# A change to a kernel

A Trainium2 kernel in raw Bass. Each change is traced through the code before it is run; then its result is given, and at the end why.

## The inputs

The reference program's inputs, by name, type and shape:

~~~text
r_dense_features: float32 [2048, 128]
ids: int32 [2048, 26]
tbl_0: float32 [1250, 128]
tbl_1: float32 [12500, 128]
tbl_2: float32 [1250, 128]
tbl_3: float32 [1250, 128]
tbl_4: float32 [125000, 128]
tbl_5: float32 [1250, 128]
tbl_6: float32 [1000, 128]
tbl_7: float32 [1000, 128]
tbl_8: float32 [1250, 128]
tbl_9: float32 [1000, 128]
tbl_10: float32 [12500, 128]
tbl_11: float32 [12500, 128]
tbl_12: float32 [1000, 128]
tbl_13: float32 [1250, 128]
tbl_14: float32 [1000, 128]
tbl_15: float32 [1000, 128]
tbl_16: float32 [1250, 128]
tbl_17: float32 [1000, 128]
tbl_18: float32 [1000, 128]
tbl_19: float32 [1250, 128]
tbl_20: float32 [1000, 128]
tbl_21: float32 [1000, 128]
tbl_22: float32 [12500, 128]
tbl_23: float32 [1250, 128]
tbl_24: float32 [12500, 128]
tbl_25: float32 [12500, 128]
W_top1: float32 [479, 512]
b_top1: float32 [512]
W_top2: float32 [512, 256]
b_top2: float32 [256]
W_top3: float32 [256, 1]
~~~

## The kernel

This version passes the check below.

~~~python
import concourse.bass as bass
from concourse import mybir
from contextlib import ExitStack
BATCH = 2048
DIM = 128
TABLE_ROWS = [1250, 12500, 1250, 1250, 125000, 1250, 1000, 1000, 1250, 1000, 12500, 12500, 1000,
              1250, 1000, 1000, 1250, 1000, 1000, 1250, 1000, 1000, 12500, 1250, 12500, 12500]
N_TABLES = len(TABLE_ROWS)
FEATURES = N_TABLES + 1
HIDDEN1 = 512
HIDDEN2 = 256
TILE = 128
N_TILES = BATCH // TILE
SLOTS = 2
GROUPS = N_TILES // SLOTS
GCOLS = SLOTS * TILE
N_ONEHOT = 7
SMALL = min(TABLE_ROWS)
ONEHOT_TABLES = [f for f in range(N_TABLES) if TABLE_ROWS[f] == SMALL][:N_ONEHOT]
GATHERED_TABLES = [f for f in range(N_TABLES) if f not in ONEHOT_TABLES]
N_GATHERED = len(GATHERED_TABLES)
TABLE_ORDER = GATHERED_TABLES + ONEHOT_TABLES
SPLIT = N_GATHERED + 1
OH_ROWS = 8
OH_PARTS = SMALL // OH_ROWS
OH_PER_BANK = 512 // GCOLS
OH_BANKS = -(-N_ONEHOT // OH_PER_BANK)
PER_BANK = 512 // TILE
T_BATCHES = -(-SPLIT // PER_BANK)
T_USES = OH_BANKS + SLOTS * T_BATCHES
assert T_USES % 2 == 0
ROWS = 32
PACK = 128 // ROWS
GMM = TILE // PACK
CHUNK = 8
CHUNKS = GMM // CHUNK
PAIR_G = FEATURES - 1
PAIRS = FEATURES * (FEATURES - 1) // 2
PAIR_KT = -(-PAIRS // 128)
KT1 = PAIR_KT + 1
M1 = HIDDEN1 // 128
M2 = HIDDEN2 // 128
UNIT = OH_ROWS * DIM
W1_UNITS = KT1 * HIDDEN1 // UNIT
UNITS = N_ONEHOT + W1_UNITS + M1 * HIDDEN2 // UNIT
STAGES = PAIR_G * GCOLS // UNIT
def pair_moves():
    moves, row = [], 0
    for f in range(FEATURES - 1):
        g = f
        while g < PAIR_G:
            n = min(PAIR_G - g, 128 - row % 128)
            moves.append((f, g, n, row // 128, row % 128))
            g += n
            row += n
    return moves
MOVES = pair_moves()
def w1_rows():
    place = [0] + [f + 1 for f in TABLE_ORDER]
    start = [f * (2 * FEATURES - f - 1) // 2 for f in range(FEATURES)]
    rows = []
    for i in range(FEATURES):
        for j in range(i + 1, FEATURES):
            f, g = sorted((place[i], place[j]))
            rows.append(start[f] + g - f - 1)
    unused = [0] * (PAIR_KT * 128 - PAIRS)
    return rows + unused + list(range(PAIRS, PAIRS + DIM))
def copies_before(n, bank):
    return (n + 1 - bank) // 2
def build(nc, dense, dense_t, ids, tables, w1, b1, w2, b2, w3, out):
    fp32 = mybir.dt.float32
    fp32r = mybir.dt.float32r
    i32 = mybir.dt.int32
    ALU = mybir.AluOpType
    ACT = mybir.ActivationFunctionType
    dense_v = dense.rearrange("(p t) d -> p t d", t=N_TILES)
    ids_v = ids.rearrange("(p t) f -> p (t f)", t=N_TILES)
    out_v = out.rearrange("(p t) o -> p (t o)", t=N_TILES)
    ctx = ExitStack()
    with ctx:
        def sb(name, shape, dt=fp32):
            return ctx.enter_context(nc.sbuf_tensor(name, shape, dt))
        def pb(name, shape):
            return ctx.enter_context(nc.psum_tensor(name, shape, fp32))
        def sem(name):
            return ctx.enter_context(nc.semaphore(name))
        ids_all = sb("ids_all", [128, N_TILES * N_TABLES], i32)
        ids_tile = sb("ids_tile", [128, SLOTS, N_GATHERED], i32)
        ids_cast = sb("ids_cast", [128, SLOTS, N_ONEHOT], fp32r)
        emb = sb("emb", [128, SLOTS, N_GATHERED, DIM])
        dns = sb("dns", [128, SLOTS, DIM])
        featT = sb("featT", [128, SLOTS, TILE, ROWS])
        gram_all = sb("gram", [128, PAIR_G * GCOLS])
        gram = gram_all[0:PAIR_G, :].rearrange("f (g n) -> f g n", g=PAIR_G)
        stage = gram_all[:, 0:STAGES * UNIT].rearrange("p (i n) -> p i n", i=STAGES)
        table_high = sb("table_high", [OH_PARTS, N_ONEHOT, OH_ROWS * DIM], fp32r)
        table_low = sb("table_low", [OH_PARTS, N_ONEHOT, OH_ROWS * DIM], fp32r)
        row_id_int = sb("row_id_int", [128, OH_ROWS], i32)
        row_id = sb("row_id", [128, OH_ROWS])
        onehot = sb("onehot", [128, 2, OH_ROWS, GCOLS], fp32r)
        x1 = sb("x1", [128, KT1, GCOLS])
        x1_high = sb("x1_high", [128, KT1, GCOLS], fp32r)
        x1_low = sb("x1_low", [128, KT1, GCOLS], fp32r)
        h1 = sb("h1", [128, 2, GCOLS])
        h1_high = sb("h1_high", [128, M1, GCOLS], fp32r)
        h1_low = sb("h1_low", [128, M1, GCOLS], fp32r)
        h2 = sb("h2", [128, M2, GCOLS])
        y = sb("y", [128, N_TILES])
        w1_high = sb("w1_high", [128, KT1, HIDDEN1], fp32r)
        w1_low = sb("w1_low", [128, KT1, HIDDEN1], fp32r)
        w2_high = sb("w2_high", [128, M1, HIDDEN2], fp32r)
        w2_low = sb("w2_low", [128, M1, HIDDEN2], fp32r)
        w3_sb = sb("w3_sb", [128, M2])
        b1_sb = sb("b1_sb", [128, M1])
        b2_sb = sb("b2_sb", [128, M2])
        ident = sb("ident", [128, 128])
        ident_r = sb("ident_r", [128, 128], fp32r)
        ps_t = [pb(f"ps_t{i}", [128, PER_BANK * TILE]) for i in range(2)]
        ps_g = [pb(f"ps_g{i}", [128, CHUNK, 128]) for i in range(2)]
        ps_m = [pb(f"ps_m{i}", [128, 512]) for i in range(2)]
        ids_loaded = sem("ids_loaded")
        ids_copied = sem("ids_copied")
        pool_passed = sem("pool_passed")
        sp_passed = sem("sp_passed")
        gathered = [sem(f"gathered{b}") for b in range(SLOTS)]
        dense_loaded = [sem(f"dense_loaded{b}") for b in range(SLOTS)]
        biases_loaded = sem("biases_loaded")
        ident_ready = sem("ident_ready")
        pads_zeroed = sem("pads_zeroed")
        row_ids_made = sem("row_ids_made")
        setup_done = sem("setup_done")
        unit_loaded = [sem(f"unit_loaded{i}") for i in range(UNITS)]
        unit_high = sem("unit_high")
        unit_low = sem("unit_low")
        ids_casted = sem("ids_casted")
        ids_spread = sem("ids_spread")
        onehot_made = sem("onehot_made")
        onehot_used = sem("onehot_used")
        transposed = sem("transposed")
        bank_copied = [sem(f"bank_copied{i}") for i in range(2)]
        gram_made = sem("gram_made")
        gram_copied = sem("gram_copied")
        pairs_packed = sem("pairs_packed")
        dense_packed = sem("dense_packed")
        x1_high_made = sem("x1_high_made")
        x1_low_made = sem("x1_low_made")
        h1_made = sem("h1_made")
        h1_copied = sem("h1_copied")
        h1_low_made = sem("h1_low_made")
        h2_made = sem("h2_made")
        h2_copied = sem("h2_copied")
        y_made = sem("y_made")
        y_copied = sem("y_copied")
        out_stored = sem("out_stored")
        def features(f, n):
            return featT[:, :, :, f:f + n].rearrange("d b s f -> d f b s")
        def transposed_batch(b, i):
            n = OH_BANKS + b * T_BATCHES + i
            k = min(PER_BANK, SPLIT - i * PER_BANK)
            src = ps_t[n % 2][:, 0:k * TILE].rearrange("d (f s) -> d f s", f=k)
            return n, src, features(i * PER_BANK, k)[:, :, b, :]
        x1_tiles = [(128, 0, PAIR_KT - 1), (PAIRS - (PAIR_KT - 1) * 128, PAIR_KT - 1, PAIR_KT), (128, PAIR_KT, KT1)]
        w1_half = KT1 // W1_UNITS
        def unit(u):
            if u < N_ONEHOT:
                src = tables[ONEHOT_TABLES[u]].rearrange("(p k) d -> p k d", k=OH_ROWS)
                return src, table_high[:, u, :], table_low[:, u, :]
            if u < N_ONEHOT + W1_UNITS:
                k = (u - N_ONEHOT) * w1_half
                src = w1.rearrange("(k p) n -> p k n", p=128)[:, k:k + w1_half, :]
                return src, w1_high[:, k:k + w1_half, :], w1_low[:, k:k + w1_half, :]
            return w2.rearrange("(k p) n -> p k n", p=128), w2_high[:, :, :], w2_low[:, :, :]
        def staged(u, like):
            room = stage[0:like.shape[0], u % STAGES, :]
            return room if len(like.shape) == 2 else room.rearrange("p (k n) -> p k n", k=like.shape[1])
        block = ctx.enter_context(nc.Block())
        @block.sync
        def _(sp):
            def load_dense(t, b):
                sp.dma_start(dns[:, b, :], dense_v[:, bass.ds(t, 1), :]).then_inc(dense_loaded[b], 16)
            def pack_x1(q, first=False):
                if not first:
                    sp.wait_ge(x1_high_made, q)
                    sp.sem_inc(sp_passed)
                    sp.wait_ge(x1_low_made, q)
                    sp.sem_inc(sp_passed)
                sp.dma_start(x1[:, PAIR_KT, :], dense_t[:, bass.ds(q * GCOLS, GCOLS)]).then_inc(dense_packed, 16)
                sp.wait_ge(gram_copied, SLOTS * CHUNKS * (q + 1))
                sp.sem_inc(sp_passed)
                for f, g, n, kt, row in MOVES:
                    sp.dma_start(x1[row:row + n, kt, :], gram[f:f + 1, g:g + n, :]).then_inc(pairs_packed, 16)
            def next_dense(q):
                for b in range(SLOTS):
                    sp.wait_ge(transposed, T_BATCHES * (SLOTS * q + b + 1))
                    sp.sem_inc(sp_passed)
                    load_dense(SLOTS * (q + 1) + b, b)
            def load_unit(u):
                src, high, _ = unit(u)
                sp.dma_start(staged(u, src), src).then_inc(unit_loaded[u], 16)
            sp.dma_start(ids_all[:, :], ids_v).then_inc(ids_loaded, 16)
            for b in range(SLOTS):
                load_dense(b, b)
            for u in range(UNITS):
                if u >= STAGES:
                    sp.wait_ge(unit_high, u - STAGES + 1)
                    sp.wait_ge(unit_low, u - STAGES + 1)
                load_unit(u)
            next_dense(0)
            sp.wait_ge(setup_done, 4)
            pack_x1(0, first=True)
            with sp.Fori(1, GROUPS - 1) as q:
                next_dense(q)
                pack_x1(q)
            pack_x1(GROUPS - 1)
            sp.wait_ge(y_copied, GROUPS)
            sp.dma_start(out_v, y[:, :]).then_inc(out_stored, 16)
            sp.wait_ge(out_stored, 16)
        @block.gpsimd
        def _(pool):
            pool.memset(ident[:, :], 0.0).then_inc(ident_ready, 1)
            pool.wait_ge(ident_ready, 1)
            pool.affine_select(out=ident[:, :], in_=ident[:, :], compare_op=ALU.not_equal, fill=1.0,
                               base=0, pattern=[[-1, 128]], channel_multiplier=1).then_inc(ident_ready, 1)
            pool.iota(row_id_int[:, :], pattern=[[1, OH_ROWS]], base=0, channel_multiplier=OH_ROWS).then_inc(row_ids_made, 1)
            def gather(q, b, first=False):
                t = SLOTS * q + b
                if not first:
                    pool.wait_ge(transposed, T_BATCHES * (t - SLOTS + 1))
                    pool.sem_inc(pool_passed)
                pool.tensor_copy(ids_tile[:, b, :], ids_all[:, bass.ds(t * N_TABLES, N_GATHERED)]).then_inc(ids_copied, 1)
                pool.wait_ge(ids_copied, t + 1)
                pool.sem_inc(pool_passed)
                for f in range(N_GATHERED):
                    pool.indirect_dma_start(
                        out=emb[:, b, f, :], out_offset=None, in_=tables[GATHERED_TABLES[f]][:, :],
                        in_offset=bass.IndirectOffsetOnAxis(ap=ids_tile[:, b, f:f + 1], axis=0),
                    ).then_inc(gathered[b], 16)
            pool.wait_ge(ids_loaded, 16)
            for b in range(SLOTS):
                gather(0, b, first=True)
            with pool.Fori(1, GROUPS) as q:
                for b in range(SLOTS):
                    gather(q, b)
        @block.tensor
        def _(pe):
            def spread_ids(i):
                for b in range(SLOTS):
                    last = nc.tensor.matmul(ps_m[i % 2][:, b * TILE:(b + 1) * TILE],
                                            ids_cast[:, b, i:i + 1].to_broadcast([128, 128]), ident_r[:, :],
                                            start=True, stop=True)
                last.then_inc(ids_spread, 1)
            def spread_first_ids(q):
                pe.wait_ge(ids_casted, q + 1)
                for i in range(2):
                    spread_ids(i)
            def bank_free(q, n):
                pe.wait_ge(bank_copied[n % 2], T_USES // 2 * q + n // 2)
            def onehot_products(q, first=False):
                for i in range(N_ONEHOT):
                    j, k = i // OH_PER_BANK, i % OH_PER_BANK
                    pe.wait_ge(onehot_made, N_ONEHOT * q + i + 1)
                    if first:
                        pe.wait_ge(unit_high, i + 1)
                        pe.wait_ge(unit_low, i + 1)
                    if k == 0 and not (first and j < 2):
                        bank_free(q, j)
                    for r in range(OH_ROWS):
                        for part in (table_high, table_low):
                            last = nc.tensor.matmul(
                                ps_t[j % 2][:, k * GCOLS:(k + 1) * GCOLS], part[:, i, r * DIM:(r + 1) * DIM],
                                onehot[0:OH_PARTS, i % 2, r, :], start=(r == 0 and part is table_high),
                                stop=(r == OH_ROWS - 1 and part is table_low))
                    last.then_inc(onehot_used, 1)
                    if i + 2 < N_ONEHOT:
                        spread_ids(i + 2)
            def transposes(q, b):
                pe.wait_ge(gathered[b], 16 * N_GATHERED * (q + 1))
                pe.wait_ge(dense_loaded[b], 16 * (q + 1))
                for i in range(T_BATCHES):
                    n = OH_BANKS + b * T_BATCHES + i
                    bank_free(q, n)
                    for k in range(min(PER_BANK, SPLIT - i * PER_BANK)):
                        f = i * PER_BANK + k
                        src = dns[:, b, :] if f == 0 else emb[:, b, f - 1, :]
                        last = nc.tensor.transpose(ps_t[n % 2][:, k * TILE:(k + 1) * TILE], src, ident[:, :])
                    last.then_inc(transposed, 1)
            def features_ready(q, b):
                for bank in range(2):
                    n = copies_before(OH_BANKS + T_BATCHES * (b + 1), bank)
                    pe.wait_ge(bank_copied[bank], T_USES // 2 * q + n)
            def gram_chunk(q, b, c, first=False):
                n = b * CHUNKS + c
                if not (first and n < 2):
                    pe.wait_ge(gram_copied, SLOTS * CHUNKS * q + n - 1)
                for k in range(CHUNK):
                    s = (c * CHUNK + k) * PACK
                    last = nc.tensor.matmul(ps_g[n % 2][:, k, 0:PACK * PAIR_G], featT[:, b, s:s + PACK, :],
                                            featT[:, b, s:s + PACK, 1:FEATURES], start=True, stop=True)
                last.then_inc(gram_made, 1)
            def split_products(out, w_high, w_low, x_high, x_low, first, final):
                nc.tensor.matmul(out, w_high, x_high, start=first, stop=False)
                nc.tensor.matmul(out, w_high, x_low, start=False, stop=False)
                return nc.tensor.matmul(out, w_low, x_high, start=False, stop=final)
            def layer1(q):
                pe.wait_ge(x1_high_made, q + 1)
                pe.wait_ge(x1_low_made, q + 1)
                for m in range(M1):
                    if m >= 2:
                        pe.wait_ge(h1_copied, M1 * q + m - 1)
                    for kt in range(KT1):
                        n = min(128, PAIRS - kt * 128) if kt < PAIR_KT else 128
                        cols = slice(m * 128, (m + 1) * 128)
                        last = split_products(ps_m[m % 2][:, 0:GCOLS], w1_high[0:n, kt, cols], w1_low[0:n, kt, cols],
                                              x1_high[0:n, kt, :], x1_low[0:n, kt, :], kt == 0, kt == KT1 - 1)
                    last.then_inc(h1_made, 1)
            def layer2(q):
                pe.wait_ge(h1_copied, M1 * (q + 1))
                pe.wait_ge(h1_low_made, M1 * (q + 1))
                for m in range(M2):
                    for kt in range(M1):
                        cols = slice(m * 128, (m + 1) * 128)
                        last = split_products(ps_m[m % 2][:, 0:GCOLS], w2_high[:, kt, cols], w2_low[:, kt, cols],
                                              h1_high[:, kt, :], h1_low[:, kt, :], kt == 0, kt == M1 - 1)
                    last.then_inc(h2_made, 1)
            def layer3(q):
                pe.wait_ge(h2_copied, M2 * (q + 1))
                for b in range(SLOTS):
                    for kt in range(M2):
                        last = nc.tensor.matmul(ps_t[0][:, b:b + 1], h2[:, kt, b * TILE:(b + 1) * TILE],
                                                w3_sb[:, kt:kt + 1], start=(kt == 0), stop=(kt == M2 - 1))
                last.then_inc(y_made, 1)
            pe.wait_ge(ident_ready, 2)
            pe.wait_ge(setup_done, 3)
            spread_first_ids(0)
            onehot_products(0, first=True)
            transposes(0, 0)
            features_ready(0, 0)
            for c in range(CHUNKS):
                gram_chunk(0, 0, c, first=True)
            transposes(0, 1)
            features_ready(0, 1)
            gram_chunk(0, 1, 0)
            spread_first_ids(1)
            for c in range(1, CHUNKS):
                gram_chunk(0, 1, c)
            pe.wait_ge(unit_high, UNITS)
            pe.wait_ge(unit_low, UNITS)
            with pe.Fori(1, GROUPS - 1) as q:
                onehot_products(q)
                transposes(q, 0)
                features_ready(q, 0)
                for c in range(CHUNKS):
                    gram_chunk(q, 0, c)
                layer1(q - 1)
                transposes(q, 1)
                layer2(q - 1)
                features_ready(q, 1)
                gram_chunk(q, 1, 0)
                layer3(q - 1)
                spread_first_ids(q + 1)
                for c in range(1, CHUNKS):
                    gram_chunk(q, 1, c)
                pe.wait_ge(y_copied, q)
            q = GROUPS - 1
            onehot_products(q)
            transposes(q, 0)
            features_ready(q, 0)
            for c in range(CHUNKS):
                gram_chunk(q, 0, c)
            layer1(q - 1)
            transposes(q, 1)
            layer2(q - 1)
            features_ready(q, 1)
            gram_chunk(q, 1, 0)
            layer3(q - 1)
            for c in range(1, CHUNKS):
                gram_chunk(q, 1, c)
            layer1(q)
            layer2(q)
            pe.wait_ge(y_copied, q)
            layer3(q)
        @block.vector
        def _(dve):
            def cast_ids(q):
                src = ids_all[:, bass.ds(q * SLOTS * N_TABLES, SLOTS * N_TABLES)].rearrange("p (b f) -> p b f", b=SLOTS)
                nc.vector.tensor_copy(ids_cast[:, :, :], src[:, :, N_GATHERED:N_TABLES]).then_inc(ids_casted, 1)
            def make_onehot(q, i):
                dve.wait_ge(ids_spread, N_ONEHOT * q + i + 1)
                if i >= 2:
                    dve.wait_ge(onehot_used, N_ONEHOT * q + i - 1)
                elif not (isinstance(q, int) and q == 0):
                    dve.wait_ge(onehot_used, N_ONEHOT * (q - 1) + (N_ONEHOT - 1 - i) // 2 * 2 + i + 1)
                nc.vector.tensor_tensor(
                    onehot[:, i % 2, :, :], ps_m[i % 2][:, 0:GCOLS].unsqueeze(1).to_broadcast([128, OH_ROWS, GCOLS]),
                    row_id[:, :].unsqueeze(2).to_broadcast([128, OH_ROWS, GCOLS]), ALU.is_equal).then_inc(onehot_made, 1)
            def copy_transposes(q, b, i):
                n, src, dst = transposed_batch(b, i)
                if n % 2 == 0:
                    dve.wait_ge(transposed, SLOTS * T_BATCHES * q + b * T_BATCHES + i + 1)
                    nc.vector.tensor_copy(dst, src).then_inc(bank_copied[0], 1)
            def split_x1(q):
                dve.wait_ge(x1_high_made, q + 1)
                for p, k0, k1 in x1_tiles:
                    last = nc.vector.tensor_sub(x1_low[0:p, k0:k1, :], x1[0:p, k0:k1, :],
                                                x1_high[0:p, k0:k1, :].bitcast(fp32))
                last.then_inc(x1_low_made, 1)
            def split_h1(q, m):
                dve.wait_ge(h1_copied, M1 * q + m + 1)
                nc.vector.tensor_sub(h1_low[:, m, :], h1[:, m % 2, :],
                                     h1_high[:, m, :].bitcast(fp32)).then_inc(h1_low_made, 1)
            def group(q, mlp=True, following=True):
                for i in range(2, N_ONEHOT):
                    make_onehot(q, i)
                if following:
                    cast_ids(q + 1)
                for i in range(T_BATCHES):
                    copy_transposes(q, 0, i)
                if mlp:
                    split_x1(q - 1)
                    for m in range(M1 - 1):
                        split_h1(q - 1, m)
                for i in range(T_BATCHES):
                    copy_transposes(q, 1, i)
                    if i == 1 and mlp:
                        split_h1(q - 1, M1 - 1)
                if following:
                    for i in range(2):
                        make_onehot(q + 1, i)
            nc.vector.memset(featT[:, :, :, FEATURES:ROWS], 0.0).then_inc(setup_done, 1)
            dve.wait_ge(row_ids_made, 1)
            nc.vector.tensor_copy(row_id[:, :], row_id_int[:, :]).then_inc(setup_done, 1)
            dve.wait_ge(ident_ready, 2)
            nc.vector.tensor_copy(ident_r[:, :], ident[:, :]).then_inc(setup_done, 1)
            nc.vector.memset(x1[:, PAIR_KT - 1, :], 0.0).then_inc(setup_done, 1)
            dve.wait_ge(ids_loaded, 16)
            dve.wait_ge(setup_done, 4)
            cast_ids(0)
            for i in range(2):
                make_onehot(0, i)
            for u in range(UNITS):
                dve.wait_ge(unit_high, u + 1)
                _, high, low = unit(u)
                nc.vector.tensor_sub(low, staged(u, low), high.bitcast(fp32)).then_inc(unit_low, 1)
            group(0, mlp=False)
            with dve.Fori(1, GROUPS - 1) as q:
                group(q)
            group(GROUPS - 1, following=False)
            split_x1(GROUPS - 1)
            for m in range(M1):
                split_h1(GROUPS - 1, m)
        @block.scalar
        def _(act):
            with nc.allow_non_contiguous_dma(reason="768 bias values, once"):
                act.dma_start(b1_sb[:, :], b1.rearrange("(m p) -> p m", p=128)).then_inc(biases_loaded, 16)
                act.dma_start(b2_sb[:, :], b2.rearrange("(m p) -> p m", p=128)).then_inc(biases_loaded, 16)
                act.dma_start(w3_sb[:, :], w3.rearrange("(m p) o -> p (m o)", p=128)).then_inc(biases_loaded, 16)
            for u in range(UNITS):
                act.wait_ge(unit_loaded[u], 16)
                _, high, _ = unit(u)
                nc.scalar.activation(high, staged(u, high), ACT.Copy).then_inc(unit_high, 1)
            def copy_products(q):
                for j in range(OH_BANKS):
                    k = min(OH_PER_BANK, N_ONEHOT - OH_PER_BANK * j)
                    act.wait_ge(onehot_used, N_ONEHOT * q + OH_PER_BANK * j + k)
                    nc.scalar.activation(
                        features(SPLIT + OH_PER_BANK * j, k),
                        ps_t[j % 2][:, 0:k * GCOLS].rearrange("d (f b s) -> d f b s", f=k, b=SLOTS),
                        ACT.Copy).then_inc(bank_copied[j % 2], 1)
            def copy_transposes(q, b):
                for i in range(T_BATCHES):
                    n, src, dst = transposed_batch(b, i)
                    if n % 2 == 1:
                        act.wait_ge(transposed, SLOTS * T_BATCHES * q + b * T_BATCHES + i + 1)
                        nc.scalar.activation(dst, src, ACT.Copy).then_inc(bank_copied[1], 1)
            def copy_gram(q, b, c):
                n = b * CHUNKS + c
                act.wait_ge(gram_made, SLOTS * CHUNKS * q + n + 1)
                cols = gram[:, :, b * TILE + c * CHUNK * PACK:b * TILE + (c + 1) * CHUNK * PACK]
                cols = cols.rearrange("f g (k s) -> f s k g", s=PACK)
                for s in range(PACK):
                    last = nc.scalar.activation(
                        cols[:, s, :, :], ps_g[n % 2][s * ROWS:s * ROWS + PAIR_G, :, s * PAIR_G:(s + 1) * PAIR_G],
                        ACT.Copy)
                last.then_inc(gram_copied, 1)
            def split_x1(q):
                act.wait_ge(dense_packed, 16 * (q + 1))
                act.wait_ge(pairs_packed, 16 * len(MOVES) * (q + 1))
                for p, k0, k1 in x1_tiles:
                    last = nc.scalar.activation(x1_high[0:p, k0:k1, :], x1[0:p, k0:k1, :], ACT.Copy)
                last.then_inc(x1_high_made, 1)
            def relu1(q, first=False):
                for m in range(M1):
                    act.wait_ge(h1_made, M1 * q + m + 1)
                    if not (first and m < 2):
                        act.wait_ge(h1_low_made, M1 * q + m - 1)
                    nc.scalar.activation(h1[:, m % 2, :], ps_m[m % 2][:, 0:GCOLS], ACT.Relu, bias=b1_sb[:, m:m + 1])
                    nc.scalar.activation(h1_high[:, m, :], ps_m[m % 2][:, 0:GCOLS], ACT.Relu,
                                         bias=b1_sb[:, m:m + 1]).then_inc(h1_copied, 1)
            def relu2(q):
                for m in range(M2):
                    act.wait_ge(h2_made, M2 * q + m + 1)
                    nc.scalar.activation(h2[:, m, :], ps_m[m % 2][:, 0:GCOLS], ACT.Relu,
                                         bias=b2_sb[:, m:m + 1]).then_inc(h2_copied, 1)
            def copy_scores(q):
                act.wait_ge(y_made, q + 1)
                nc.scalar.activation(y[:, bass.ds(q * SLOTS, SLOTS)], ps_t[0][:, 0:SLOTS], ACT.Copy).then_inc(y_copied, 1)
            def group(q, mlp=True, first_mlp=False):
                copy_products(q)
                copy_transposes(q, 0)
                for c in range(CHUNKS):
                    if mlp and c == 0:
                        split_x1(q - 1)
                    copy_gram(q, 0, c)
                if mlp:
                    relu1(q - 1, first=first_mlp)
                copy_transposes(q, 1)
                if mlp:
                    relu2(q - 1)
                copy_gram(q, 1, 0)
                if mlp:
                    copy_scores(q - 1)
                for c in range(1, CHUNKS):
                    copy_gram(q, 1, c)
            act.wait_ge(unit_low, UNITS)
            group(0, mlp=False)
            act.wait_ge(biases_loaded, 48)
            group(1, first_mlp=True)
            with act.Fori(2, GROUPS) as q:
                group(q)
            split_x1(GROUPS - 1)
            relu1(GROUPS - 1)
            relu2(GROUPS - 1)
            copy_scores(GROUPS - 1)
def kernel(**inputs):
    import numpy as _np
    import concourse.bacc as _bacc
    from concourse import mybir as _mybir
    from concourse.bass_utils import run_bass_kernel_spmd as _run
    nc = _bacc.Bacc("TRN2", target_bir_lowering=False, num_devices=1)
    by_tile = _np.asarray(inputs["r_dense_features"]).reshape(TILE, N_TILES, DIM).transpose(2, 1, 0)
    inputs["dense_t"] = by_tile.reshape(DIM, BATCH)
    names = ["r_dense_features", "dense_t", "ids"] + [f"tbl_{f}" for f in range(N_TABLES)]
    names += ["W_top1", "b_top1", "W_top2", "b_top2", "W_top3"]
    arrays, args = {}, {}
    for name in names:
        a = inputs[name]
        if name == "ids":
            a = a[:, TABLE_ORDER]
        if name == "W_top1":
            a = a[w1_rows()]
        a = _np.ascontiguousarray(a)
        arrays[f"in_{name}_dram"] = a
        args[name] = nc.dram_tensor(f"in_{name}_dram", a.shape, _mybir.dt.from_np(a.dtype), kind="ExternalInput").ap()
    out = nc.dram_tensor("out_0_dram", (BATCH, 1), _mybir.dt.float32, kind="ExternalOutput").ap()
    build(nc, args["r_dense_features"], args["dense_t"], args["ids"], [args[f"tbl_{f}"] for f in range(N_TABLES)], args["W_top1"],
          args["b_top1"], args["W_top2"], args["b_top2"], args["W_top3"], out)
    r = _run(nc, [arrays], core_ids=[0])
    return r.results[0]["out_0_dram"]
~~~

## The check

Each version is built for the chip and then run in the instruction-level simulator with its race detector on. The run must end, and the outputs must be finite and agree with the reference within bounds. A version can fail by a data race, a semaphore race, a deadlock, NaN or inf, wrong values, a read of memory that it has not written, or a refusal by the build. The simulator fills memory that was never written with NaN and refuses most reads of bytes that still belong to an earlier tile.

## Change 1, to the kernel above

~~~diff
--- before.py
+++ after.py
@@ -14,7 +14,7 @@
 SLOTS = 2
 GROUPS = N_TILES // SLOTS
 GCOLS = SLOTS * TILE
-N_ONEHOT = 7
+N_ONEHOT = 6
 SMALL = min(TABLE_ROWS)
 ONEHOT_TABLES = [f for f in range(N_TABLES) if TABLE_ROWS[f] == SMALL][:N_ONEHOT]
 GATHERED_TABLES = [f for f in range(N_TABLES) if f not in ONEHOT_TABLES]
@@ -27,8 +27,7 @@
 OH_BANKS = -(-N_ONEHOT // OH_PER_BANK)
 PER_BANK = 512 // TILE
 T_BATCHES = -(-SPLIT // PER_BANK)
-T_USES = OH_BANKS + SLOTS * T_BATCHES
-assert T_USES % 2 == 0
+BANK_USES = [OH_BANKS + (T_BATCHES + 1) // 2, T_BATCHES + T_BATCHES // 2]
 ROWS = 32
 PACK = 128 // ROWS
 GMM = TILE // PACK
@@ -65,8 +64,12 @@
             rows.append(start[f] + g - f - 1)
     unused = [0] * (PAIR_KT * 128 - PAIRS)
     return rows + unused + list(range(PAIRS, PAIRS + DIM))
-def copies_before(n, bank):
-    return (n + 1 - bank) // 2
+def batches_after(i):
+    return [k for k in range(T_BATCHES) if max(0, N_ONEHOT - 1 - T_BATCHES + k) == i]
+def batch_use(b, i):
+    if b == 0:
+        return 1, i
+    return (0, OH_BANKS + i // 2) if i % 2 == 0 else (1, T_BATCHES + i // 2)
 def build(nc, dense, dense_t, ids, tables, w1, b1, w2, b2, w3, out):
     fp32 = mybir.dt.float32
     fp32r = mybir.dt.float32r
@@ -155,10 +158,10 @@
         def features(f, n):
             return featT[:, :, :, f:f + n].rearrange("d b s f -> d f b s")
         def transposed_batch(b, i):
-            n = OH_BANKS + b * T_BATCHES + i
+            bank = batch_use(b, i)[0]
             k = min(PER_BANK, SPLIT - i * PER_BANK)
-            src = ps_t[n % 2][:, 0:k * TILE].rearrange("d (f s) -> d f s", f=k)
-            return n, src, features(i * PER_BANK, k)[:, :, b, :]
+            src = ps_t[bank][:, 0:k * TILE].rearrange("d (f s) -> d f s", f=k)
+            return bank, src, features(i * PER_BANK, k)[:, :, b, :]
         x1_tiles = [(128, 0, PAIR_KT - 1), (PAIRS - (PAIR_KT - 1) * 128, PAIR_KT - 1, PAIR_KT), (128, PAIR_KT, KT1)]
         w1_half = KT1 // W1_UNITS
         def unit(u):
@@ -253,41 +256,46 @@
                 pe.wait_ge(ids_casted, q + 1)
                 for i in range(2):
                     spread_ids(i)
-            def bank_free(q, n):
-                pe.wait_ge(bank_copied[n % 2], T_USES // 2 * q + n // 2)
-            def onehot_products(q, first=False):
+            def bank_free(q, bank, use):
+                if not (isinstance(q, int) and BANK_USES[bank] * q + use == 0):
+                    pe.wait_ge(bank_copied[bank], BANK_USES[bank] * q + use)
+            def onehot_product(q, i, first=False):
+                j, k = i // OH_PER_BANK, i % OH_PER_BANK
+                pe.wait_ge(onehot_made, N_ONEHOT * q + i + 1)
+                if first:
+                    pe.wait_ge(unit_high, i + 1)
+                    pe.wait_ge(unit_low, i + 1)
+                if k == 0:
+                    bank_free(q, 0, j)
+                for r in range(OH_ROWS):
+                    for part in (table_high, table_low):
+                        last = nc.tensor.matmul(
+                            ps_t[0][:, k * GCOLS:(k + 1) * GCOLS], part[:, i, r * DIM:(r + 1) * DIM],
+                            onehot[0:OH_PARTS, i % 2, r, :], start=(r == 0 and part is table_high),
+                            stop=(r == OH_ROWS - 1 and part is table_low))
+                last.then_inc(onehot_used, 1)
+                if i + 2 < N_ONEHOT:
+                    spread_ids(i + 2)
+            def transpose_batch(q, b, i):
+                if i == 0:
+                    pe.wait_ge(gathered[b], 16 * N_GATHERED * (q + 1))
+                    pe.wait_ge(dense_loaded[b], 16 * (q + 1))
+                bank, use = batch_use(b, i)
+                bank_free(q, bank, use)
+                for k in range(min(PER_BANK, SPLIT - i * PER_BANK)):
+                    f = i * PER_BANK + k
+                    src = dns[:, b, :] if f == 0 else emb[:, b, f - 1, :]
+                    last = nc.tensor.transpose(ps_t[bank][:, k * TILE:(k + 1) * TILE], src, ident[:, :])
+                last.then_inc(transposed, 1)
+            def products_and_transposes(q, first=False):
                 for i in range(N_ONEHOT):
-                    j, k = i // OH_PER_BANK, i % OH_PER_BANK
-                    pe.wait_ge(onehot_made, N_ONEHOT * q + i + 1)
-                    if first:
-                        pe.wait_ge(unit_high, i + 1)
-                        pe.wait_ge(unit_low, i + 1)
-                    if k == 0 and not (first and j < 2):
-                        bank_free(q, j)
-                    for r in range(OH_ROWS):
-                        for part in (table_high, table_low):
-                            last = nc.tensor.matmul(
-                                ps_t[j % 2][:, k * GCOLS:(k + 1) * GCOLS], part[:, i, r * DIM:(r + 1) * DIM],
-                                onehot[0:OH_PARTS, i % 2, r, :], start=(r == 0 and part is table_high),
-                                stop=(r == OH_ROWS - 1 and part is table_low))
-                    last.then_inc(onehot_used, 1)
-                    if i + 2 < N_ONEHOT:
-                        spread_ids(i + 2)
-            def transposes(q, b):
-                pe.wait_ge(gathered[b], 16 * N_GATHERED * (q + 1))
-                pe.wait_ge(dense_loaded[b], 16 * (q + 1))
-                for i in range(T_BATCHES):
-                    n = OH_BANKS + b * T_BATCHES + i
-                    bank_free(q, n)
-                    for k in range(min(PER_BANK, SPLIT - i * PER_BANK)):
-                        f = i * PER_BANK + k
-                        src = dns[:, b, :] if f == 0 else emb[:, b, f - 1, :]
-                        last = nc.tensor.transpose(ps_t[n % 2][:, k * TILE:(k + 1) * TILE], src, ident[:, :])
-                    last.then_inc(transposed, 1)
+                    onehot_product(q, i, first)
+                    for k in batches_after(i):
+                        transpose_batch(q, 0, k)
             def features_ready(q, b):
                 for bank in range(2):
-                    n = copies_before(OH_BANKS + T_BATCHES * (b + 1), bank)
-                    pe.wait_ge(bank_copied[bank], T_USES // 2 * q + n)
+                    uses = BANK_USES[bank] if b == 1 else (OH_BANKS, T_BATCHES)[bank]
+                    pe.wait_ge(bank_copied[bank], BANK_USES[bank] * q + uses)
             def gram_chunk(q, b, c, first=False):
                 n = b * CHUNKS + c
                 if not (first and n < 2):
@@ -301,18 +309,18 @@
                 nc.tensor.matmul(out, w_high, x_high, start=first, stop=False)
                 nc.tensor.matmul(out, w_high, x_low, start=False, stop=False)
                 return nc.tensor.matmul(out, w_low, x_high, start=False, stop=final)
-            def layer1(q):
-                pe.wait_ge(x1_high_made, q + 1)
-                pe.wait_ge(x1_low_made, q + 1)
-                for m in range(M1):
-                    if m >= 2:
-                        pe.wait_ge(h1_copied, M1 * q + m - 1)
-                    for kt in range(KT1):
-                        n = min(128, PAIRS - kt * 128) if kt < PAIR_KT else 128
-                        cols = slice(m * 128, (m + 1) * 128)
-                        last = split_products(ps_m[m % 2][:, 0:GCOLS], w1_high[0:n, kt, cols], w1_low[0:n, kt, cols],
-                                              x1_high[0:n, kt, :], x1_low[0:n, kt, :], kt == 0, kt == KT1 - 1)
-                    last.then_inc(h1_made, 1)
+            def layer1(q, m):
+                if m == 0:
+                    pe.wait_ge(x1_high_made, q + 1)
+                    pe.wait_ge(x1_low_made, q + 1)
+                if m >= 2:
+                    pe.wait_ge(h1_copied, M1 * q + m - 1)
+                for kt in range(KT1):
+                    n = min(128, PAIRS - kt * 128) if kt < PAIR_KT else 128
+                    cols = slice(m * 128, (m + 1) * 128)
+                    last = split_products(ps_m[m % 2][:, 0:GCOLS], w1_high[0:n, kt, cols], w1_low[0:n, kt, cols],
+                                          x1_high[0:n, kt, :], x1_low[0:n, kt, :], kt == 0, kt == KT1 - 1)
+                last.then_inc(h1_made, 1)
             def layer2(q):
                 pe.wait_ge(h1_copied, M1 * (q + 1))
                 pe.wait_ge(h1_low_made, M1 * (q + 1))
@@ -331,54 +339,43 @@
                 last.then_inc(y_made, 1)
             pe.wait_ge(ident_ready, 2)
             pe.wait_ge(setup_done, 3)
+            def group(q, mlp=True, following=True):
+                first = isinstance(q, int) and q == 0
+                products_and_transposes(q, first)
+                features_ready(q, 0)
+                for c in range(CHUNKS):
+                    gram_chunk(q, 0, c, first)
+                if mlp:
+                    for m in range(M1):
+                        layer1(q - 1, m)
+                        if m < M1 - 2:
+                            transpose_batch(q, 1, m)
+                    for i in range(M1 - 2, T_BATCHES):
+                        transpose_batch(q, 1, i)
+                    layer2(q - 1)
+                else:
+                    for i in range(T_BATCHES):
+                        transpose_batch(q, 1, i)
+                features_ready(q, 1)
+                for c in range(CHUNKS):
+                    gram_chunk(q, 1, c)
+                    if c == 0 and mlp:
+                        layer3(q - 1)
+                    if c == 0 and following:
+                        spread_first_ids(q + 1)
+                if mlp:
+                    pe.wait_ge(y_copied, q)
             spread_first_ids(0)
-            onehot_products(0, first=True)
-            transposes(0, 0)
-            features_ready(0, 0)
-            for c in range(CHUNKS):
-                gram_chunk(0, 0, c, first=True)
-            transposes(0, 1)
-            features_ready(0, 1)
-            gram_chunk(0, 1, 0)
-            spread_first_ids(1)
-            for c in range(1, CHUNKS):
-                gram_chunk(0, 1, c)
+            group(0, mlp=False)
             pe.wait_ge(unit_high, UNITS)
             pe.wait_ge(unit_low, UNITS)
             with pe.Fori(1, GROUPS - 1) as q:
-                onehot_products(q)
-                transposes(q, 0)
-                features_ready(q, 0)
-                for c in range(CHUNKS):
-                    gram_chunk(q, 0, c)
-                layer1(q - 1)
-                transposes(q, 1)
-                layer2(q - 1)
-                features_ready(q, 1)
-                gram_chunk(q, 1, 0)
-                layer3(q - 1)
-                spread_first_ids(q + 1)
-                for c in range(1, CHUNKS):
-                    gram_chunk(q, 1, c)
-                pe.wait_ge(y_copied, q)
-            q = GROUPS - 1
-            onehot_products(q)
-            transposes(q, 0)
-            features_ready(q, 0)
-            for c in range(CHUNKS):
-                gram_chunk(q, 0, c)
-            layer1(q - 1)
-            transposes(q, 1)
-            layer2(q - 1)
-            features_ready(q, 1)
-            gram_chunk(q, 1, 0)
-            layer3(q - 1)
-            for c in range(1, CHUNKS):
-                gram_chunk(q, 1, c)
-            layer1(q)
-            layer2(q)
-            pe.wait_ge(y_copied, q)
-            layer3(q)
+                group(q)
+            group(GROUPS - 1, following=False)
+            for m in range(M1):
+                layer1(GROUPS - 1, m)
+            layer2(GROUPS - 1)
+            layer3(GROUPS - 1)
         @block.vector
         def _(dve):
             def cast_ids(q):
@@ -393,11 +390,10 @@
                 nc.vector.tensor_tensor(
                     onehot[:, i % 2, :, :], ps_m[i % 2][:, 0:GCOLS].unsqueeze(1).to_broadcast([128, OH_ROWS, GCOLS]),
                     row_id[:, :].unsqueeze(2).to_broadcast([128, OH_ROWS, GCOLS]), ALU.is_equal).then_inc(onehot_made, 1)
-            def copy_transposes(q, b, i):
-                n, src, dst = transposed_batch(b, i)
-                if n % 2 == 0:
-                    dve.wait_ge(transposed, SLOTS * T_BATCHES * q + b * T_BATCHES + i + 1)
-                    nc.vector.tensor_copy(dst, src).then_inc(bank_copied[0], 1)
+            def copy_transposes(q, i):
+                bank, src, dst = transposed_batch(1, i)
+                dve.wait_ge(transposed, SLOTS * T_BATCHES * q + T_BATCHES + i + 1)
+                nc.vector.tensor_copy(dst, src).then_inc(bank_copied[bank], 1)
             def split_x1(q):
                 dve.wait_ge(x1_high_made, q + 1)
                 for p, k0, k1 in x1_tiles:
@@ -413,16 +409,16 @@
                     make_onehot(q, i)
                 if following:
                     cast_ids(q + 1)
-                for i in range(T_BATCHES):
-                    copy_transposes(q, 0, i)
                 if mlp:
                     split_x1(q - 1)
-                    for m in range(M1 - 1):
+                    for m in range(M1 - 2):
                         split_h1(q - 1, m)
-                for i in range(T_BATCHES):
-                    copy_transposes(q, 1, i)
-                    if i == 1 and mlp:
-                        split_h1(q - 1, M1 - 1)
+                        copy_transposes(q, m)
+                    split_h1(q - 1, M1 - 2)
+                    copy_transposes(q, M1 - 2)
+                    split_h1(q - 1, M1 - 1)
+                for i in range(M1 - 1 if mlp else 0, T_BATCHES):
+                    copy_transposes(q, i)
                 if following:
                     for i in range(2):
                         make_onehot(q + 1, i)
@@ -458,20 +454,23 @@
                 act.wait_ge(unit_loaded[u], 16)
                 _, high, _ = unit(u)
                 nc.scalar.activation(high, staged(u, high), ACT.Copy).then_inc(unit_high, 1)
-            def copy_products(q):
-                for j in range(OH_BANKS):
-                    k = min(OH_PER_BANK, N_ONEHOT - OH_PER_BANK * j)
-                    act.wait_ge(onehot_used, N_ONEHOT * q + OH_PER_BANK * j + k)
-                    nc.scalar.activation(
-                        features(SPLIT + OH_PER_BANK * j, k),
-                        ps_t[j % 2][:, 0:k * GCOLS].rearrange("d (f b s) -> d f b s", f=k, b=SLOTS),
-                        ACT.Copy).then_inc(bank_copied[j % 2], 1)
-            def copy_transposes(q, b):
-                for i in range(T_BATCHES):
-                    n, src, dst = transposed_batch(b, i)
-                    if n % 2 == 1:
-                        act.wait_ge(transposed, SLOTS * T_BATCHES * q + b * T_BATCHES + i + 1)
-                        nc.scalar.activation(dst, src, ACT.Copy).then_inc(bank_copied[1], 1)
+            def copy_product(q, j):
+                k = min(OH_PER_BANK, N_ONEHOT - OH_PER_BANK * j)
+                act.wait_ge(onehot_used, N_ONEHOT * q + OH_PER_BANK * j + k)
+                nc.scalar.activation(
+                    features(SPLIT + OH_PER_BANK * j, k),
+                    ps_t[0][:, 0:k * GCOLS].rearrange("d (f b s) -> d f b s", f=k, b=SLOTS),
+                    ACT.Copy).then_inc(bank_copied[0], 1)
+            def copy_transposes(q, i):
+                bank, src, dst = transposed_batch(0, i)
+                act.wait_ge(transposed, SLOTS * T_BATCHES * q + i + 1)
+                nc.scalar.activation(dst, src, ACT.Copy).then_inc(bank_copied[bank], 1)
+            def copy_first_half(q):
+                for i in range(N_ONEHOT):
+                    if i % OH_PER_BANK == OH_PER_BANK - 1 or i == N_ONEHOT - 1:
+                        copy_product(q, i // OH_PER_BANK)
+                    for k in batches_after(i):
+                        copy_transposes(q, k)
             def copy_gram(q, b, c):
                 n = b * CHUNKS + c
                 act.wait_ge(gram_made, SLOTS * CHUNKS * q + n + 1)
@@ -505,16 +504,13 @@
                 act.wait_ge(y_made, q + 1)
                 nc.scalar.activation(y[:, bass.ds(q * SLOTS, SLOTS)], ps_t[0][:, 0:SLOTS], ACT.Copy).then_inc(y_copied, 1)
             def group(q, mlp=True, first_mlp=False):
-                copy_products(q)
-                copy_transposes(q, 0)
+                copy_first_half(q)
                 for c in range(CHUNKS):
                     if mlp and c == 0:
                         split_x1(q - 1)
                     copy_gram(q, 0, c)
                 if mlp:
                     relu1(q - 1, first=first_mlp)
-                copy_transposes(q, 1)
-                if mlp:
                     relu2(q - 1)
                 copy_gram(q, 1, 0)
                 if mlp:
~~~

### Trace

1. Hunks in order.
   - `N_ONEHOT` becomes 6. This resizes `ids_tile`, `ids_cast`, `emb`, `table_high` and `table_low`, and reorders ids and W1.
   - `T_USES` becomes `BANK_USES`. `copies_before` becomes `batches_after` and `batch_use`. `transposed_batch` takes its bank from the latter.
   - PE: `bank_free`, `onehot_product` (always `ps_t[0]`), `transpose_batch`, the interleaving, and new thresholds in `features_ready`.
   - PE: `layer1` is split by m, and `group` replaces the written-out sequences.
   - DVE: copies only b=1, between `split_h1` calls.
   - ACT: copies products and b=0 interleaved, and loses the b=1 copies.

2. Constants. Gathered tables are 20, SPLIT is 21, OH_BANKS is 3 and T_BATCHES is 6 (five batches of 4, one of 1). Products fill features 21-22, 23-24 and 25-26, and with 0-20 that makes 27. UNITS is 6+2+1 = 9 and STAGES is 6656//1024 = 6. `ids[:, TABLE_ORDER]` and `w1_rows()` are both derived from the new order, so the columns agree. `emb` gains 1 KiB per partition while the two tables lose 8 KiB, so space shrinks.

3. Bank uses. `batch_use(0, i)` gives bank 1, uses 0..5. For b=1, i=0,2,4 give bank 0, uses 3,4,5, and i=1,3,5 give bank 1, uses 6,7,8. Products take bank 0, uses 0,1,2. Totals are 6 and 9, and `BANK_USES` evaluates to [3+3, 6+3] = [6, 9]. The counts agree.

4. Does the interleaving emit each b=0 batch once? `batches_after(i)` selects k with max(0, k-1) == i: i=0 gives 0,1; i=1..4 give 2,3,4,5; i=5 gives none. PE order is P0 t0 t1 P1 t2 P2 t3 P3 t4 P4 t5 P5. ACT order is t0 t1, product pair 0, t2, t3, pair 1, t4, t5, pair 2. P2 needs `bank_copied[0] >= 6q+1`, and ACT reaches pair 0 after t0 and t1, both issued before P2. P4 needs 6q+2, with pair 1 before it likewise. t1 needs `bank_copied[1] >= 9q+1`, given by copying t0. No cycle appears here.

5. Semaphore race on `bank_copied`, since both now take increments from ACT and DVE? Bank 1, group q: ACT raises 9q to 9q+6. The first DVE increment follows transpose (1,1), issued only after `bank_free(q, 1, 6)` has seen 9q+6. DVE then raises to 9q+9, and `features_ready(q, 1)` waits for 9q+9 before next-group t0. Bank 0: ACT raises to 6q+3, and transpose (1,0) waits for exactly that before DVE can add; DVE reaches 6q+6. The numbers for q=0 are 3/6 and 6/9, for q=3 they are 21/24 and 33/36, for q=7 they are 45/48 and 69/72. Each value has one possible producer, because every use waits for the previous use's copy. The first use at q=0 has no earlier owner, so its skipped wait is harmless.

6. PSUM conflicts. ACT may read bank 1 while PE writes products in bank 0, which are different banks. The Trainium skill's PSUM page makes same-bank access by two engines an error; each bank's next writer waits for its reader. Pair members k=0 and k=1 in bank 0 are sequential complete groups, and the transposes between them are in bank 1, so a cleared has_written bit damages no open sum.

7. Does `layer3` collide in `ps_t[0]`? It follows `features_ready(q, 1)`, so all six uses are copied. `pe.wait_ge(y_copied, q)` closes the group before the next P0. In the last group it demands 7, supplied by `copy_scores(6)`; the final `layer3(7)` comes after it.

8. `ps_m` and one-hot slots with six tables. `layer1` m=0 and m=1 follow P4 and P5, whose waits on `onehot_made` cover DVE's reads of indices 4 and 5. The first `make_onehot` waits evaluate to 6(q-1)+5 and 6(q-1)+6, the last users of slots 0 and 1. `ids_spread` gains 2+4 = 6 per group. `cast_ids(q+1)` follows `make_onehot(q, 5)`, which waited for 6q+6, so `ids_cast` is no longer being read.

9. Deadlock in the second half? PE: L0 t0 L1 t1 L2 L3 t2 t3 t4 t5 layer2. DVE: s0 c0 s1 c1 s2 c2 s3 c3 c4 c5. ACT: relu 0..3, then relu2. L3 needs relu 1. Relu 3 waits `h1_low_made >= M1*q+2`, met by s0 and s1; relu 2 needs only s0. c2 waits for t2, and t2 needs L3 plus c0 (bank 0, use 4), neither of which needs s2's successor. t3 needs c1, t4 needs c2 and t5 needs c3. c3 follows s3, which needs relu 3, which needs L3. Every edge points backwards. With `mlp=False`, DVE copies 0..5 and PE transposes 0..5 plainly.

10. `featT` hazards. ACT copies of slot 0 at q wait for `transposed >= 12q+i+1`, and product copies for both slots wait for `onehot_used` of q. PE issues both after all gram chunks of q-1, and the tensor engine page says matmuls complete in program order. DVE writes slot 1 while `gram_chunk(q, 0)` may read slot 0; those are disjoint. `features_ready(q, 0)` waits for 6q+3 and 9q+6, covering features 0-26 of slot 0. The (q, 1) form covers slot 1. Columns 27-31 are zeroed under `setup_done`.

11. Input reuse. `transposed` gains 12 per group, b=0's six first, so the Pool threshold 6(t-1) and the SP threshold 6(2q+b+1) still mean the slot is fully read. `gathered[b]` at 16·20(q+1) matches 20 gathers, checked at i == 0 before any batch reads `emb` or `dns`.

12. Start-up. P0 waits on unit 0, then t0 on the gathers. t1 needs an ACT copy, and ACT first finishes nine units and waits for `unit_low`. DVE makes one-hots 0 and 1 before the units, and the units wait on nothing from PE past `spread_first_ids(0)`. PE's stall is therefore finite. x1 and gram handoffs keep their waits: ACT's `split_x1(q-1)` still precedes `copy_gram(q, 0, 0)`.

13. Builder side: removed names `T_USES` and `copies_before` have no remaining use, and no GpSimd operand enters PSUM. The riskiest new access is DVE's share in bank 1 and its counter, closed by `bank_free(q, bank, use)` with use 6 for transpose (1,1). No fault was found; the forecast is a pass.

Verdict before the run: it passes the check (chance of passing: 90 in 100).

### Result

The version passed the check.

## Why change 1 passed

A near version deadlocked:

~~~text
DeadlockException: Deadlock detected!
simulate(): machine quiescent with 25 timeline(s) still parked — deadlock:
  core 0 I-1635: parked on SemWait { wait: SyncWait { sync_type: semaphore, id: 125, ant_name: Some("ids_spread"), wait_mode: sem_ge_imm, wait_value: Some(4), wait_reg: None }, receive_overhead_ns: 11 }
  core 0 I-1843: parked on SemWait { wait: SyncWait { sync_type: semaphore, id: 128, ant_name: Some("transposed"), wait_mode: sem_ge_imm, wait_value: Some(2), wait_reg: None }, receive_overhead_ns: 8 }
[cut]
~~~

From that version to this one:

~~~diff
--- before.py
+++ after.py
@@ -65,4 +65,6 @@
     unused = [0] * (PAIR_KT * 128 - PAIRS)
     return rows + unused + list(range(PAIRS, PAIRS + DIM))
+def batches_after(i):
+    return [k for k in range(T_BATCHES) if max(0, N_ONEHOT - 1 - T_BATCHES + k) == i]
 def batch_use(b, i):
     if b == 0:
@@ -289,6 +291,6 @@
                 for i in range(N_ONEHOT):
                     onehot_product(q, i, first)
-                    if N_ONEHOT - 1 - T_BATCHES <= i < N_ONEHOT - 1:
-                        transpose_batch(q, 0, i - (N_ONEHOT - 1 - T_BATCHES))
+                    for k in batches_after(i):
+                        transpose_batch(q, 0, k)
             def features_ready(q, b):
                 for bank in range(2):
@@ -468,6 +470,6 @@
                     if i % OH_PER_BANK == OH_PER_BANK - 1 or i == N_ONEHOT - 1:
                         copy_product(q, i // OH_PER_BANK)
-                    if N_ONEHOT - 1 - T_BATCHES <= i < N_ONEHOT - 1:
-                        copy_transposes(q, i - (N_ONEHOT - 1 - T_BATCHES))
+                    for k in batches_after(i):
+                        copy_transposes(q, k)
             def copy_gram(q, b, c):
                 n = b * CHUNKS + c
~~~

The easiest place to break is the interleaving of slot 0's six transposes with six products. `batches_after(i)` selects k where `max(0, N_ONEHOT - 1 - T_BATCHES + k) == i`. Here that is max(0, k-1), so i=0 gives batches 0 and 1, and i=1..4 give 2..5. PE and ACT use the same function, so every batch is issued and copied once.

The near version used `N_ONEHOT - 1 - T_BATCHES <= i < N_ONEHOT - 1`, with lower bound -1. Its batch index was i+1, so batch 0 would need i=-1 and was dropped on both engines. After the first product, PE's batch 1 needs `bank_copied[1]` at 1, which only batch 0's copy could give. ACT's first copy, batch 1, waits for `transposed` at 2, which matches I-1843. `ids_spread` had reached 2+1 = 3, so `make_onehot(0, 3)` waits for 4, likely I-1635. PE's own wait falls in the cut part of the message, so it is inferred from the code.

The deciding rule comes from the code: each bank use waits for the copy of the use before it. A clamp that keeps batch 0 removes the deadlock. The `BANK_USES` totals of 6 and 9 then match the increments.

The trace in hindsight. Step 4 decided it: it ran `batches_after(i)` for every i and found each batch once, the point on which the near version failed.

Step 10 is false in "DVE writes slot 1 while `gram_chunk(q, 0)` may read slot 0". In `group`, every `transpose_batch(q, 1, ...)` follows all `gram_chunk(q, 0, c)`, and the first DVE copy waits for `transposed` at 12q+7. The Trainium skill's TensorE page has matmuls completing in program order, so those writes come after the reads. The step's conclusion stands.

The pass bears out, in the simulator, the shared `bank_copied` counters of step 5 and the second-half order of step 9. Nothing was run on a chip. No step rested on left-out lines.

To carry over. When batches are interleaved into another loop by index arithmetic, and the counts change, enumerate the indices for every trip, negative starts included, and confirm on the producing and copying engines that each batch occurs exactly once before trusting the semaphore totals.
